# A change to a kernel

A Trainium2 kernel in raw Bass. Each change is traced through the code before it is run; then its result is given, and at the end why.

## The inputs

From the reference program:

~~~python
kernel_name = 'mk_flamingo_gated_d4_seqx_r8_41e615'
~~~

The reference program's inputs, by name, type and shape:

~~~text
x: float32 [4, 256, 256]
ctx_1024: float32 [4, 256, 128]
fside_BxSx2_0: float32 [4, 256, 2]
fside_BxS2xS2_0: float32 [4, 256, 256]
g_xattn: float32 [4]
g_ffn: float32 [4]
L0_xattn_in_proj_w: float32 [256, 128]
L0_xattn_conv_w: float32 [256, 4]
L0_xattn_conv_b: float32 [256]
L0_xattn_x_proj_w: float32 [40, 256]
L0_xattn_dt_proj_w: float32 [256, 8]
L0_xattn_dt_proj_b: float32 [256]
L0_xattn_A_log: float32 [256, 16]
L0_xattn_D: float32 [256]
L0_ffn_A: float32 [8, 64, 256]
L0_ffn_B: float32 [8, 256, 64]
L0_ffn_Wr: float32 [8, 256]
L0_ffn_br: float32 [8]
L1_xattn_Wq: float32 [256, 2048]
L1_xattn_Wk: float32 [128, 2048]
L1_xattn_Wv: float32 [128, 2048]
L1_xattn_Wo: float32 [2048, 256]
L1_xattn_gq: float32 [128]
L1_xattn_gk: float32 [128]
L1_ffn_w_gate: float32 [1024, 256]
L1_ffn_w_up: float32 [1024, 256]
L1_ffn_w_down: float32 [256, 1024]
L2_xattn_Wq: float32 [256, 256]
L2_xattn_Wkv: float32 [128, 512]
L2_xattn_Wout: float32 [256, 256]
L2_xattn_bout: float32 [256]
L2_ffn_gate_w: float32 [8, 256]
L2_ffn_w_up: float32 [8, 1024, 256]
L2_ffn_w_down: float32 [8, 256, 512]
L3_ffn_gate_w: float32 [256, 768]
L3_ffn_up_w: float32 [256, 768]
L3_ffn_down_w: float32 [768, 256]
L3_ffn_gate_scale: float32 [768]
L3_ffn_up_scale: float32 [768]
L3_ffn_down_scale: float32 [256]
~~~

## The kernel

This version passes the check below. Parts that the changes do not touch are left out, as marked.

~~~python
from contextlib import ExitStack
import numpy as np
import concourse.bass as bass
from concourse import mybir
ALU = mybir.AluOpType
ACT = mybir.ActivationFunctionType
AX = mybir.AxisListType
F32 = mybir.dt.float32
BF16 = mybir.dt.bfloat16
F16 = mybir.dt.float16
P = 128
NB, SEQ, DM = 4, 256, 256
NT = NB * SEQ // P
NTOK = NB * SEQ
# ... lines 15 to 19 left out
SORTED = (2 * NTOK + 8 * (P - 1)) // P * P
STAGES = (0, 1, 2, 3, 4, 5, 6, 7)
def await_count(engine, semaphore, value):
    if isinstance(value, int) and value <= 0:
        return
    engine.wait_ge(semaphore, value)
class Core:
    def __init__(self, nc, ctx, dram):
        self.nc, self.dram = nc, dram
        sb = lambda name, shape, dt=F32: ctx.enter_context(nc.sbuf_tensor(name, shape, dt))
        self.X = sb("X", [P, NT, DM])
        self.xn = sb("xn", [P, NT, DM])
        self.xnT = sb("xnT", [P, DC, NTOK])
# ... lines 33 to 40 left out
        self.bank = ctx.enter_context(nc.psum_tensor("bank", [P, 8, HALF], F32))
        self.semaphores = []
        self.sorted_x = nc.dram_tensor("moe_sorted_x", [SORTED, DM], F32).ap()
# ... lines 44 to 67 left out
        return self.stack.__exit__(*e)
    def sb(self, name, shape, dt=F32):
        return self.stack.enter_context(self.nc.sbuf_tensor(f"{self.name}_{name}", shape, dt))
    def sem(self, name):
        self.core.semaphores.append(self.nc.alloc_semaphore(name=f"{self.name}_{name}"))
        return self.core.semaphores[-1]
    def norm_vector(self, dve):
        c = self.core
        halves = [range(h * NT // 2, (h + 1) * NT // 2) for h in range(2)]
        for tiles in halves:
            for t in tiles:
                dve.bn_stats(c.stats[:, t, :], c.X[:, t, :]).then_inc(self.stats_done, 1)
            for t in tiles:
                dve.wait_ge(self.stats_done, t + 1)
                dve.bn_aggr(c.meanvar[:, t, :], c.stats[:, t, :]).then_inc(self.aggr_done, 1)
        for h, tiles in enumerate(halves):
            cols = slice(tiles[0], tiles[-1] + 1)
            dve.wait_ge(self.root_done, h + 1)
            dve.reciprocal(c.rstd[:, cols], c.rstd[:, cols]).then_inc(self.rstd_done, 1)
            dve.wait_ge(self.rstd_done, h + 1)
            for t in tiles:
                dve.tensor_scalar(c.xn[:, t, :], c.X[:, t, :], c.meanvar[:, t, 0:1], c.rstd[:, t:t + 1],
                                  ALU.subtract, ALU.mult).then_inc(self.xn_ready, 1)
    def norm_tensor(self, pe):
        c = self.core
        for t in range(NT):
            pe.wait_ge(self.xn_ready, t + 1)
            for k in range(DC):
                last = pe.transpose(c.bank[:, 2 * k + t // 4, (t % 4) * P:(t % 4 + 1) * P],
                                    c.xn[:, t, k * P:(k + 1) * P], c.ident[:, :])
            last.then_inc(self.turned, 1)
    def norm_root(self, act):
        c = self.core
        for h in range(2):
            cols = slice(h * NT // 2, (h + 1) * NT // 2)
            act.wait_ge(self.aggr_done, (h + 1) * NT // 2)
            act.activation(c.rstd[:, cols], c.meanvar[:, cols, 1], ACT.Sqrt, bias=c.eps[:, 0:1]).then_inc(self.root_done, 1)
    def norm_bring(self, act):
        c = self.core
        for h in range(2):
            act.wait_ge(self.turned, 4 * (h + 1))
            for k in range(DC):
                act.copy(c.xnT[:, k, h * HALF:(h + 1) * HALF], c.bank[:, 2 * k + h, :]).then_inc(self.xnT_ready, 1)
    def norm_scalar(self, act):
        self.norm_root(act)
        self.norm_bring(act)
def stage_store(core):
    nc, d = core.nc, core.dram
    with core.stage("store") as s:
        stored = s.sem("stored")
        with nc.Block() as block:
            @block.sync
            def _(sp):
                sp.dma_start(d["out"].rearrange("(t p) d -> p t d", p=P), core.X[:, :, :]).then_inc(stored, 16)
                sp.wait_ge(stored, 16)
def stage_ssm(core):
    nc, d = core.nc, core.dram
    NS, TAPS, DR = 16, 4, 8
    CC = 2
    PAD = TAPS - 1
    XR = 2 * NS + DR
    NROW = 4
    STEPS = CC * NS
    LOG1P = (-0.22763299, 0.33254349, -0.49999199, 1.0)
    with core.stage("ssm") as s:
        w_in, ctxT = s.sb("w_in", [P, CC * P]), s.sb("ctxT", [P, NTOK])
        widths = (TAPS, 1, 1, 1, NS, XR)
        chan = s.sb("chan", [P, CC, sum(widths)])
        starts = np.cumsum((0,) + widths).tolist()
        conv_w, conv_b, dt_b, skip, a_log, w_x = (chan[:, :, a:a + w] for a, w in zip(starts, widths))
        raw_gates = s.sb("raw_gates", [P, 8])
        a_neg = s.sb("a_neg", [P, CC, NS])
        w_dt2 = s.sb("w_dt2", [XR, CC * P])
        skip_diag = s.sb("skip_diag", [P, CC, P])
        select3 = s.sb("select3", [96, NS * P], BF16)
        padded = s.sb("padded", [P, CC, NB, SEQ + PAD])
        conv = s.sb("conv", [P, CC, NTOK])
        u, delta, du, positive = (s.sb(n, [P, CC, NTOK]) for n in ("u", "delta", "du", "positive"))
        x_rows = s.sb("x_rows", [XR, NTOK])
        rest = s.sb("rest", [2 * NS, NTOK])
        mid = s.sb("mid", [2 * NS, NTOK], BF16)
        parts = s.sb("parts", [96, NTOK], BF16)
        b_row = s.sb("b_row", [P, NROW, NTOK])
        drive = s.sb("drive", [P, 2, NTOK])
        state = s.sb("state", [P, 2, NTOK])
        seen = s.sb("seen", [P, 2, NTOK])
        small, is_small = s.sb("small", [P, CC, NTOK]), s.sb("is_small", [P, CC, NTOK], mybir.dt.uint8)
        series = conv
        silu_z = s.sb("silu_z", [P, NT, DM])
        b_spill = nc.dram_tensor("ssm_b_spill", [NS, NTOK], F32).ap()
        names = ("w_s", "x_s", "s_s", "gates_s", "set_up", "blank_set",
                 "in_done", "pad_ready", "padded_zero", "conv_done", "u_ready", "rows_done", "rows_ready",
# ... lines 160 to 172 stand in the diff
                sp.dma_start(w_in[:, :], d["l0x_in"]).then_inc(S["w_s"], 16)
                sp.dma_start(ctxT[:, :], d["ctxT"]).then_inc(S["w_s"], 16)
                sp.dma_start(chan[:, :, :], d["l0x_chan"].rearrange("(c p) k -> p c k", p=P)).then_inc(S["w_s"], 16)
                sp.dma_start(w_dt2[2 * NS:XR, :], d["l0x_dt2"]).then_inc(S["w_s"], 16)
                for j, g in enumerate(("g_xattn", "g_ffn")):
                    sp.dma_start(raw_gates[:, 4 * j:4 * j + 4], d[g].partition_broadcast(P)).then_inc(S["gates_s"], 16)
                sp.dma_start(core.ident[:, :], d["ident"]).then_inc(S["x_s"], 16)
                sp.dma_start(core.X[:, :, :], d["x"].rearrange("(t p) d -> p t d", p=P)).then_inc(S["x_s"], 16)
                sp.dma_start(select3[:, :], d["select3"][:, NS * P:2 * NS * P]).then_inc(S["s_s"], 16)
                sp.dma_start(core.identh[:, :], d["identh"]).then_inc(S["s_s"], 16)
                sp.wait_ge(S["blank_set"], 1)
                sp.dma_start(core.sorted_x.rearrange("(i p) n -> p i n", p=P),
                             core.blank[:, :].unsqueeze(1).to_broadcast([P, SORTED // P, DM])).then_inc(core.sorted_zero, 16)
                sp.wait_ge(S["rows_ready"], 1)
                sp.dma_start(b_spill, x_rows[0:NS, :]).then_inc(S["b_spilled"], 16)
                sp.wait_ge(S["b_spilled"], 16)
                for n in range(NS):
                    if n >= NROW:
                        sp.wait_ge(S["drive_ready"], CC * (n - NROW + 1))
                    sp.dma_start(b_row[:, n % NROW, :], b_spill[n, :].partition_broadcast(P)).then_inc(b_in[n % NROW], 16)
            @block.tensor
            def _(pe):
                pe.wait_ge(S["w_s"], 4 * 16)
                for k in range(CC):
                    for h in range(2):
                        last = pe.matmul(bank[:, 2 * k + h, :], w_in[:, k * P:(k + 1) * P],
                                         ctxT[:, h * HALF:(h + 1) * HALF], start=True, stop=True)
                    last.then_inc(S["in_done"], 1)
                pe.wait_ge(S["u_ready"], CC)
                for h in range(2):
                    for k in range(CC):
                        last = pe.matmul(bank[0:XR, 4 + h, :], w_x[:, k, :], u[:, k, h * HALF:(h + 1) * HALF],
                                         start=k == 0, stop=k == CC - 1)
                last.then_inc(S["rows_done"], 1)
                pe.wait_ge(S["rows_ready"], 1)
                for k in range(CC):
                    for h in range(2):
                        last = pe.matmul(bank[:, 2 * k + h, :], w_dt2[2 * NS:XR, k * P:(k + 1) * P],
                                         x_rows[2 * NS:XR, h * HALF:(h + 1) * HALF], start=True, stop=True)
                    last.then_inc(S["dt2_done"], 1)
                pe.wait_ge(S["diag_ready"], CC)
                pe.wait_ge(S["parts_ready"], 1)
                for k in range(CC):
                    for h in range(2):
                        pe.matmul(bank[:, 4 + 2 * k + h, :], skip_diag[:, k, :], u[:, k, h * HALF:(h + 1) * HALF],
                                  start=True, stop=False, skip_group_check=True)
                pe.wait_ge(S["s_s"], 2 * 16)
                pe.wait_ge(S["abs_done"], CC)
# ... lines 221 to 234 stand in the diff
                    last.then_inc(S["summed"], 1)
                pe.wait_ge(S["x_s"], 2 * 16)
                c_rows(0)
                for n in range(NS):
                    gather(CC * n)
                    if n + 1 < NS:
                        c_rows(n + 1)
                    gather(CC * n + 1)
                for t in range(NT):
                    b, h = t // 2, t % 2
                    if t % 4 == 0:
                        pe.wait_ge(S["y_ready"], 3 + t // 4)
                    if t >= 4:
                        pe.wait_ge(S["added"], t - 3)
                    for k in range(CC):
                        last = pe.transpose(bank[:, t % 4, k * P:(k + 1) * P],
                                            seen[:, k, b * SEQ + h * P:b * SEQ + (h + 1) * P], core.ident[:, :])
                    last.then_inc(S["y_turned"], 1)
            @block.scalar
            def _(act):
                act.wait_ge(S["padded_zero"], 1)
                for k in range(CC):
                    act.wait_ge(S["in_done"], k + 1)
                    for h in range(2):
                        last = act.copy(padded[:, k, 2 * h:2 * h + 2, PAD:PAD + SEQ],
                                        bank[:, 2 * k + h, :].rearrange("p (b n) -> p b n", b=2))
                    last.then_inc(S["pad_ready"], 1)
                for k in range(CC):
                    act.wait_ge(S["conv_done"], k + 1)
                    act.activation(u[:, k, :], conv[:, k, :], ACT.Silu, bias=conv_b[:, k, :]).then_inc(S["u_ready"], 1)
                act.wait_ge(S["set_up"], 2)
                s.norm_root(act)
                act.wait_ge(S["rows_done"], 1)
                act.copy(two(x_rows[:, :]), bank[0:XR, 4:6, :]).then_inc(S["rows_ready"], 1)
                act.wait_ge(S["rows_ready"], 1)
                act.copy(parts[0:2 * NS, :], x_rows[0:2 * NS, :]).then_inc(S["parts_hi"], 1)
                act.wait_ge(S["w_s"], 4 * 16)
                act.preload_act_table_set("natural_log_exp_and_others")
                act.activation(a_neg[:, :, :], a_log[:, :, :], ACT.Exp).then_inc(S["a_exp"], 1)
                for k in range(CC):
                    act.wait_ge(S["dt2_done"], k + 1)
                    act.activation(two(delta[:, k, :]), bank[:, 2 * k:2 * k + 2, :], ACT.Abs, bias=dt_b[:, k, :]
                                   ).then_inc(S["abs_done"], 1)
                    act.wait_ge(S["abs_done"], k + 1)
                    act.activation(small[:, k, :], delta[:, k, :], ACT.Exp, scale=-1.0).then_inc(S["e_ready"], 1)
                for k in range(CC):
                    act.wait_ge(S["e_ready"], k + 1)
                    act.activation(delta[:, k, :], small[:, k, :], ACT.Ln, bias=1.0).then_inc(S["soft"], 1)
                    act.activation(two(positive[:, k, :]), bank[:, 2 * k:2 * k + 2, :], ACT.Relu, bias=dt_b[:, k, :]
                                   ).then_inc(S["positive_ready"], 1)
                act.wait_ge(S["a_ready"], 1)
                act.wait_ge(S["banks_zero"], 1)
                def decays(m):
                    n, k = m // CC, m % CC
                    if n == 0:
                        act.wait_ge(S["delta_ready"], k + 1)
                    for h in range(2):
                        i = 2 * m + h
                        if i >= 2:
                            act.wait_ge(S["scanned"], i - 1)
                        act.activation(batches(bank[:, h, :])[:, :, 1:SEQ], batches(delta[:, k, h * HALF:(h + 1) * HALF])[:, :, 1:SEQ],
                                       ACT.Exp, scale=a_neg[:, k, n:n + 1]).then_inc(S["decay_ready"], 1)
                for m in range(STEPS):
                    decays(m)
                act.wait_ge(s.xn_ready, NT)
                act.activation(silu_z[:, :, :], core.xn[:, :, :], ACT.Silu).then_inc(S["silu_z_done"], 1)
                act.wait_ge(S["gates_s"], 2 * 16)
                act.activation(core.gates[:, :], raw_gates[:, :], ACT.Tanh).then_inc(S["silu_z_done"], 1)
            @block.gpsimd
            def _(pool):
                pool.memset(padded[:, :, :, 0:PAD], 0.0).then_inc(S["padded_zero"], 1)
                pool.memset(core.blank[:, :], 0.0).then_inc(S["blank_set"], 1)
                pool.wait_ge(S["w_s"], 4 * 16)
                pool.wait_ge(S["x_s"], 2 * 16)
                for k in range(CC):
                    pool.tensor_scalar(skip_diag[:, k, :], core.ident[:, :], skip[:, k, :], None, ALU.mult
                                       ).then_inc(S["diag_ready"], 1)
                for k in range(CC):
                    pool.wait_ge(S["e_ready"], k + 1)
                    pool.tensor_scalar(is_small[:, k, :], small[:, k, :], 1.0 / 16, None, ALU.is_lt).then_inc(S["small_known"], 1)
                for k in range(CC):
                    pool.wait_ge(S["delta_ready"], k + 1)
                    pool.tensor_tensor(du[:, k, :], delta[:, k, :], u[:, k, :], ALU.mult).then_inc(S["du_ready"], 1)
                pool.wait_ge(S["du_ready"], CC)
                def drives(m):
                    n, k = m // CC, m % CC
                    if k == 0:
                        pool.wait_ge(b_in[n % NROW], 16 * (n // NROW + 1))
# ... lines 323 to 330 stand in the diff
                def chain(ins):
                    steps[0] += 1
                    ins.then_inc(S["step"], 1)
                    dve.wait_ge(S["step"], steps[0])
                dve.memset(core.ones[:, :], 1.0).then_inc(S["set_up"], 1)
                dve.memset(core.eps[:, :], LN_EPS).then_inc(S["set_up"], 1)
                dve.wait_ge(S["w_s"], 4 * 16)
                dve.wait_ge(S["padded_zero"], 1)
                for k in range(CC):
                    dve.wait_ge(S["pad_ready"], k + 1)
                    out = conv[:, k, :].rearrange("p (b n) -> p b n", b=NB)
                    tap = lambda j: padded[:, k, :, j:j + SEQ]
                    chain(dve.tensor_scalar(out, tap(0), conv_w[:, k, 0:1], None, ALU.mult))
                    for j in range(1, TAPS):
                        ins = dve.scalar_tensor_tensor(out, tap(j), conv_w[:, k, j:j + 1], out, ALU.mult, ALU.add)
                        if j < TAPS - 1:
                            chain(ins)
                    ins.then_inc(S["conv_done"], 1)
                dve.wait_ge(S["x_s"], 2 * 16)
                s.norm_vector(dve)
                dve.wait_ge(S["parts_hi"], 1)
                chain(dve.tensor_tensor(rest[:, :], x_rows[0:2 * NS, :], parts[0:2 * NS, :], ALU.subtract))
                chain(dve.tensor_copy(mid[:, :], rest[:, :]))
                dve.tensor_copy(parts[2 * NS:4 * NS, :], mid[:, :])
                dve.tensor_tensor(parts[4 * NS:6 * NS, :], rest[:, :], mid[:, :], ALU.subtract).then_inc(S["parts_ready"], 1)
                dve.wait_ge(S["a_exp"], 1)
                dve.tensor_scalar(a_neg[:, :, :], a_neg[:, :, :], -1.0, None, ALU.mult).then_inc(S["a_ready"], 1)
                for k in range(CC):
                    dve.wait_ge(S["e_ready"], k + 1)
                    chain(dve.tensor_scalar(series[:, k, :], small[:, k, :], LOG1P[0], None, ALU.mult))
                    for c in LOG1P[1:]:
                        chain(dve.scalar_tensor_tensor(series[:, k, :], series[:, k, :], c, small[:, k, :], ALU.add, ALU.mult))
                    dve.wait_ge(S["small_known"], k + 1)
                    dve.wait_ge(S["soft"], k + 1)
                    chain(dve.copy_predicated(delta[:, k, :], is_small[:, k, :], series[:, k, :]))
                    dve.wait_ge(S["positive_ready"], k + 1)
                    dve.tensor_tensor(delta[:, k, :], positive[:, k, :], delta[:, k, :], ALU.add).then_inc(S["delta_ready"], 1)
                    if k == 0:
                        dve.wait_ge(S["positive_ready"], CC)
                        dve.memset(bank[:, 0:2, 0:HALF].rearrange("p h (b n) -> p h b n", n=SEQ)[:, :, :, 0:1], 0.0
                                   ).then_inc(S["banks_zero"], 1)
                def scan(m):
# ... lines 373 to 379 stand in the diff
                        dve.tensor_tensor_scan(state[:, k, half], bank[:, h, :], drive[:, k, half], 0.0,
                                               ALU.mult, ALU.add).then_inc(S["scanned"], 1)
                def see(m):
                    n, k = m // CC, m % CC
                    dve.wait_ge(S["scanned"], 2 * m + 2)
                    dve.wait_ge(S["c_done"], n + 1)
                    if m >= 2:
                        dve.wait_ge(S["summed"], m - 1)
                    dve.tensor_tensor(two(seen[:, k, :]), two(state[:, k, :]), bank[:, 2:4, :], ALU.mult
                                      ).then_inc(S["seen_ready"], 1)
# ... lines 390 to 397 stand in the diff
                    z = silu_z[:, :, :].rearrange("p (b c) n -> p c b n", c=CC)[:, k, :, :]
                    for h in range(2):
                        dve.tensor_tensor(batches(seen[:, k, h * HALF:(h + 1) * HALF]), batches(bank[:, 4 + 2 * k + h, :]),
                                          z[:, 2 * h:2 * h + 2, :], ALU.mult).then_inc(S["y_ready"], 1)
                for t in range(NT):
                    dve.wait_ge(S["y_turned"], t + 1)
                    dve.scalar_tensor_tensor(core.X[:, t, :], bank[:, t % 4, 0:DM], gate, core.X[:, t, :],
                                             ALU.mult, ALU.add).then_inc(S["added"], 1)
def one_hot_max(dve, s, chain, e, m, rank8, rank, top, hot):
    wide = lambda a: a.unsqueeze(2).to_broadcast([P, NT, 8])
    chain(dve.tensor_tensor(rank, e, wide(m), ALU.is_equal))
    chain(dve.tensor_tensor(rank, rank, rank8, ALU.mult))
    chain(dve.tensor_reduce(top, rank, AX.X, ALU.max))
    chain(dve.tensor_tensor(hot, rank, wide(top), ALU.is_equal))
def stage_lora_moe(core):
    nc, d = core.nc, core.dram
    NE, RANK = 8, 64
    ER = NE * RANK
    JC = ER // P
    with core.stage("lora") as s:
        wA, wB, wR = s.sb("wA", [P, DC, ER]), s.sb("wB", [P, JC, DM]), s.sb("wR", [P, DC, NE])
        bias, rank8 = s.sb("bias", [P, NE]), s.sb("rank8", [P, NE])
        lg, e8, rank, hot = (s.sb(n, [P, NT, NE]) for n in ("lg", "e8", "rank", "hot"))
        m1, emax, top, total, coef = (s.sb(n, [P, NT]) for n in ("m1", "emax", "top", "total", "coef"))
        hm = s.sb("hm", [P, 2, ER])
        hmT = s.sb("hmT", [P, 2, JC, P])
        loaded, logits, shifted, exps, chained, coefs = (s.sem(n) for n in (
            "loaded", "logits", "shifted", "exps", "chained", "coefs"))
        h_done, masked, h_turned, hT_ready, out_done, added = (s.sem(n) for n in (
            "h_done", "masked", "h_turned", "hT_ready", "out_done", "added"))
        bank = core.bank
        lgp = bank[:, 4, 0:NT * NE].rearrange("p (t e) -> p t e", e=NE)
        gate = core.gates[:, 4:5]
        with nc.Block() as block:
            @block.sync
            def _(sp):
                sp.dma_start(wR[:, :, :], d["l0_Wr"].rearrange("(c p) e -> p c e", p=P)).then_inc(loaded, 16)
                sp.dma_start(bias[:, :], d["l0_br"].partition_broadcast(P)).then_inc(loaded, 16)
                sp.dma_start(rank8[:, :], d["rank8"]).then_inc(loaded, 16)
                sp.dma_start(wA[:, :, :], d["l0_A"].rearrange("(c p) e -> p c e", p=P)).then_inc(loaded, 16)
                sp.dma_start(wB[:, :, :], d["l0_B"].rearrange("(c p) e -> p c e", p=P)).then_inc(loaded, 16)
            @block.tensor
            def _(pe):
                s.norm_tensor(pe)
                pe.wait_ge(loaded, 5 * 16)
                pe.wait_ge(s.xnT_ready, 4)
                for t in range(NT):
                    for c in range(DC):
                        last = pe.matmul(lgp[:, t, :], core.xnT[:, c, t * P:(t + 1) * P], wR[:, c, :],
                                         start=c == 0, stop=c == DC - 1)
                last.then_inc(logits, 1)
                def hidden(t):
                    if t >= 2:
                        pe.wait_ge(masked, t - 1)
                    for c in range(DC):
                        last = pe.matmul(bank[:, t % 2, :], core.xnT[:, c, t * P:(t + 1) * P], wA[:, c, :],
                                         start=c == 0, stop=c == DC - 1)
                    last.then_inc(h_done, 1)
                def turn(t):
                    pe.wait_ge(masked, t + 1)
                    if t >= 2:
                        pe.wait_ge(hT_ready, t - 1)
                    for j in range(JC):
                        last = pe.transpose(bank[:, 2 + t % 2, j * P:(j + 1) * P], hm[:, t % 2, j * P:(j + 1) * P],
                                            core.ident[:, :])
                    last.then_inc(h_turned, 1)
                def out(t):
                    pe.wait_ge(hT_ready, t + 1)
                    if t >= 2:
                        pe.wait_ge(added, t - 1)
                    for j in range(JC):
                        last = pe.matmul(bank[:, 5 + t % 2, 0:DM], hmT[:, t % 2, j, :], wB[:, j, :],
                                         start=j == 0, stop=j == JC - 1)
                    last.then_inc(out_done, 1)
                hidden(0)
                for t in range(NT):
                    if t + 1 < NT:
                        hidden(t + 1)
                    turn(t)
                    if t >= 1:
# ... lines 478 to 490 left out
            def _(dve):
# ... lines 492 to 511 left out
                def add(t):
                    dve.wait_ge(out_done, t + 1)
                    dve.scalar_tensor_tensor(core.X[:, t, :], bank[:, 5 + t % 2, 0:DM], gate, core.X[:, t, :],
                                             ALU.mult, ALU.add).then_inc(added, 1)
# ... lines 516 to 526 left out
def stage_attention_16(core):
# ... lines 528 to 534 left out
    with core.stage("a16") as s:
        ctxT, ctx_nat = s.sb("ctxT", [P, NTOK]), s.sb("ctx_nat", [P, NT, CTX])
# ... lines 537 to 540 left out
        keys, wvo = s.sb("keys", [P, NH, NTOK]), s.sb("wvo", [P, NH, DM])
# ... lines 542 to 553 left out
        names = ("gain_done", "k_done", "k_squared", "k_sums", "k_logs", "k_rows", "key_ready", "vo_done", "vo_ready",
                 "added", "q_done", "q_squared", "q_ready", "q_sums", "q_logs", "q_factors", "s_done", "top", "bias_ready",
                 "exp_done", "inv_ready", "p_ready", "p_turned", "hi_ready", "pT_ready", "row_topped", "sum_done",
                 "scale_step", "c_scaled", "c_hi_ready", "c_split", "mix_done", "mixT_ready", "out_done")
        S = {n: s.sem(n) for n in names}
        bank = core.bank
        gate = core.gates[:, 1:2]
        with nc.Block() as block:
# ... lines 562 to 588 left out
            def _(pe):
# ... lines 590 to 707 left out
                pe.wait_ge(S["added"], 1)
# ... lines 709 to 828 left out
            def _(dve):
# ... lines 830 to 896 left out
                def add(m):
# ... lines 898 to 903 left out
                    last.then_inc(S["added"], 1)
# ... lines 905 to 917 left out
def stage_bitnet(core):
# ... lines 919 to 924 left out
    with core.stage("bit") as s:
# ... lines 926 to 934 left out
        xqT = s.sb("xqT", [P, DC, NTOK], BF16)
# ... lines 936 to 951 left out
        h_done, h_read, fq_ready, fq_turned, fqT_ready, out_done, added = (s.sem(n) for n in (
            "h_done", "h_read", "fq_ready", "fq_turned", "fqT_ready", "out_done", "added"))
        bank = core.bank
        gate = core.gates[:, 5:6]
        half_bf = lambda b: bank[:, b, :].bitcast(BF16)
        with nc.Block() as block:
# ... lines 958 to 964 left out
            def _(pe):
# ... lines 966 to 1017 left out
                def down(t):
# ... lines 1019 to 1021 left out
                    else:
                        pe.wait_ge(added, t)
# ... lines 1024 to 1105 left out
            def _(dve):
# ... lines 1107 to 1148 left out
                def butterflies(t):
                    dve.wait_ge(h_done, 2 * t + 2)
                    f0, f1 = fly[:, 0, :], fly[:, 1, :]
                    pair = lambda a, m: a.rearrange("p (a two b) -> p a two b", two=2, b=m * P)
# ... lines 1153 to 1172 left out
                def add(t):
                    dve.wait_ge(out_done, t + 1)
                    dve.scalar_tensor_tensor(core.X[:, t, :], bank[:, 6, 0:DM], back2[:, t:t + 1], core.X[:, t, :],
                                             ALU.mult, ALU.add).then_inc(added, 1)
# ... lines 1177 to 1183 left out
def stage_attention_32(core):
# ... lines 1185 to 1204 left out
    with core.stage("a32") as s:
        ctxT, wq, wkv, wout = s.sb("ctxT", [P, NTOK]), s.sb("wq", [P, DC, DM]), s.sb("wkv", [P, 2 * DM]), s.sb("wout", [P, DC, DM])
# ... lines 1207 to 1217 left out
        q_stack, k_stack = s.sb("q_stack", [P, NQ, NTOK], F16), s.sb("k_stack", [P, NQ, NTOK], F16)
# ... lines 1219 to 1223 left out
        names = ("w_in", "pos_in", "step", "angles_ready", "trig_done", "tall_ready", "bounded", "scaled", "w_scaled", "ident16_ready",
# ... lines 1225 to 1227 left out
                 "inv_done", "attn_ready", "attn_turned", "attnT_ready", "out_done", "bias_added", "added")
        S = {n: s.sem(n) for n in names}
        placed = [s.sem(f"placed{k}") for k in range(NSH)]
        bank = core.bank
# ... lines 1232 to 1235 left out
        with nc.Block() as block:
            @block.sync
            def _(sp):
# ... lines 1239 to 1243 left out
                sp.dma_start(bout[:, :], d["l2x_bout"].partition_broadcast(P)).then_inc(S["w_in"], 16)
# ... lines 1245 to 1251 left out
            def _(pe):
# ... lines 1253 to 1390 left out
                for t in range(NT):
# ... lines 1392 to 1394 left out
                    if t >= 2:
                        pe.wait_ge(S["added"], t - 1)
# ... lines 1397 to 1502 left out
            def _(dve):
# ... lines 1504 to 1538 left out
                pairs = lambda a: a.rearrange("p t (k two) -> p t k two", two=2)
# ... lines 1540 to 1546 left out
                at = lambda a, e: a.rearrange("p (h n two) -> p h n two", two=2, n=HD // 2)[:, :, :, e]
                def rotate(t):
# ... lines 1549 to 1552 left out
                    for e in range(2):
                        last = dve.tensor_tensor(at(crossed[:, t % 2, :], e), at(bank[:, t % 2, :], 1 - e),
                                                 wide(sin8[:, t, :].rearrange("p (n two) -> p n two", two=2)[:, :, e]), ALU.mult)
# ... lines 1556 to 1600 left out
                for t in range(NT):
                    dve.wait_ge(S["out_done"], t + 1)
                    dve.scalar_tensor_tensor(core.X[:, t, :], bank[:, 2 + t % 2, 0:DM], gate, core.X[:, t, :],
                                             ALU.mult, ALU.add).then_inc(S["added"], 1)
def stage_moe(core):
# ... lines 1606 to 1608 left out
    NTILE = (2 * NTOK + NE * (P - 1)) // P
    NSLOT = NTILE * P
    XBUF, YBUF = 3, 3
    with core.stage("moe") as s:
# ... lines 1613 to 1618 left out
        before, ones_h = s.sb("before", [P, P], BF16), s.sb("ones_h", [P, P], BF16)
# ... lines 1620 to 1630 left out
        sorted_y = nc.dram_tensor("moe_sorted_y", [NSLOT, DM], F32).ap()
# ... lines 1632 to 1636 left out
        x_turned, xT_ready, up_done, silu_done, mixed, a_turned, aT_ready, down_done, y_ready = (s.sem(n) for n in (
            "x_turned", "xT_ready", "up_done", "silu_done", "mixed", "a_turned", "aT_ready", "down_done", "y_ready"))
        fetched = [s.sem(f"fetched{t}") for t in range(NT)]
        added = s.sem("added")
        bank = core.bank
# ... lines 1642 to 1645 left out
        with nc.Block() as block:
            @block.sync
            def _(sp):
# ... lines 1649 to 1659 left out
                def store(i):
                    sp.wait_ge(y_ready, i + 1)
# ... lines 1662 to 1672 left out
            def _(pe):
# ... lines 1674 to 1721 left out
                def down(i):
                    e = experts[i]
                    pe.wait_ge(aT_ready, i + 1)
                    if i >= 2:
                        pe.wait_ge(y_ready, i - 1)
# ... lines 1727 to 1794 left out
            def _(dve):
# ... lines 1796 to 1845 left out
                def bring_y(i):
# ... lines 1847 to 1849 left out
                    dve.tensor_copy(y[:, i % YBUF, :], bank[:, 6 + i % 2, 0:DM]).then_inc(y_ready, 1)
# ... lines 1851 to 1856 left out
                for k in range(2):
                    for t in range(NT):
                        if k == 0:
                            dve.wait_ge(fetched[t], 2 * 16)
                        else:
                            dve.wait_ge(added, t + 1)
                        dve.scalar_tensor_tensor(core.X[:, t, :], back[:, t, k, :], share[:, k, t:t + 1], core.X[:, t, :],
                                                 ALU.mult, ALU.add).then_inc(added, 1)
def stage_smooth_quant(core):
# ... lines 1866 to 1868 left out
    with core.stage("sq") as s:
        wide = lambda r: CHUNKS[r] * P
        w_nat = [s.sb("w_nat", [P, NT, DM]), s.sb("ctx_nat", [P, NT, CTX])]
        w_turn = [s.sb("w_turn", [P, DC, NTOK]), s.sb("ctx_turn", [P, 1, NTOK])]
# ... lines 1873 to 1886 left out
        w_scale_row = [s.sb(f"w_scale_row{r}", [P, NTOK]) for r in range(2)]
        xq = [s.sb(f"xq{r}", [P, NT, wide(r)], BF16) for r in range(2)]
        wq = [s.sb(f"wq{r}", [P, NT, wide(r)], BF16) for r in range(2)]
        xqT = [s.sb(f"xqT{r}", [P, CHUNKS[r], NTOK], BF16) for r in range(2)]
        wqT = [s.sb(f"wqT{r}", [P, CHUNKS[r], NTOK], BF16) for r in range(2)]
# ... lines 1892 to 1894 left out
        w_in, c_in, step = s.sem("w_in"), s.sem("c_in"), s.sem("step")
# ... lines 1896 to 1904 left out
        bank = core.bank
# ... lines 1906 to 1910 left out
        with nc.Block() as block:
            @block.sync
            def _(sp):
                sp.dma_start(w_turn[0][:, :, :], d["l3x_wT"].rearrange("(c p) n -> p c n", p=P)).then_inc(w_in, 16)
                sp.dma_start(w_nat[0][:, :, :], d["l3x_w"].rearrange("(t p) n -> p t n", p=P)).then_inc(w_in, 16)
                sp.dma_start(w_turn[1][:, :, :], d["ctxT"].rearrange("(c p) n -> p c n", p=P)).then_inc(c_in, 16)
                sp.dma_start(w_nat[1][:, :, :], d["ctx"].rearrange("(t p) n -> p t n", p=P)).then_inc(c_in, 16)
# ... lines 1918 to 1982 left out
            def _(pool):
                for r in range(2):
                    pool.wait_ge((w_in, c_in)[r], 2 * 16)
# ... lines 1986 to 1992 left out
            def _(dve):
# ... lines 1994 to 2002 left out
                def quantised(r, turned_x):
# ... lines 2004 to 2013 left out
                    if r == 0:
                        dve.wait_ge(c_in, 2 * 16)
# ... lines 2016 to 2065 left out
def stage_fp8_ffn(core):
# ... lines 2067 to 2072 left out
    with core.stage("fp8") as s:
# ... lines 2074 to 2079 left out
        x_hi, x_lo = s.sb("x_hi", [P, DC, NTOK], F16), s.sb("x_lo", [P, DC, NTOK], F16)
# ... lines 2081 to 2083 left out
        f_parts = [s.sb(f"f_part{i}", [P, JC, NTOK], BF16) for i in range(3)]
# ... lines 2085 to 2090 left out
        gate_up, silu_done, fused, out_done, times, added = (s.sem(n) for n in (
            "gate_up", "silu_done", "fused", "out_done", "times", "added"))
        bank = core.bank
# ... lines 2094 to 2099 left out
        with nc.Block() as block:
            @block.sync
            def _(sp):
# ... lines 2103 to 2106 left out
                sp.dma_start(ds[:, :], d["l3_down_scale"].partition_broadcast(P)).then_inc(scales, 16)
# ... lines 2108 to 2189 left out
            def _(dve):
# ... lines 2191 to 2230 left out
                for t in range(NT):
                    dve.wait_ge(out_done, t // 2 + 1)
                    if t >= 2:
                        dve.wait_ge(added, t - 1)
# ... lines 2235 to 2237 left out
                    dve.scalar_tensor_tensor(core.X[:, t, :], scaled[:, t % 2, :], gate, core.X[:, t, :],
                                             ALU.mult, ALU.add).then_inc(added, 1)
# ... lines 2240 to 2306 left out
def kernel(**inputs):
# ... lines 2308 to 2313 left out
    for group in (_layouts(_np, {k: _np.asarray(v) for k, v in inputs.items()}), _constants(_np)):
        for name, a in group.items():
            a = _np.ascontiguousarray(a)
            arrays[f"in_{name}_dram"] = a
            dram[name] = nc.dram_tensor(f"in_{name}_dram", a.shape, _mybir.dt.from_np(a.dtype), kind="ExternalInput").ap()
    dram["out"] = nc.dram_tensor("out_0_dram", (NTOK, DM), F32, kind="ExternalOutput").ap()
# ... lines 2320 to 2322 left out
~~~

## The check

Each version is built for the chip and then run in the instruction-level simulator with its race detector on. The run must end, and the outputs must be finite and agree with the reference within bounds. A version can fail by a data race, a semaphore race, a deadlock, NaN or inf, wrong values, a read of memory that it has not written, or a refusal by the build. The simulator fills memory that was never written with NaN and refuses most reads of bytes that still belong to an earlier tile.

## Change 1, to the kernel above

~~~diff
--- before.py
+++ after.py
@@ -160,13 +160,21 @@
                  "dt2_done", "abs_done", "e_ready", "positive_ready", "small_known", "delta_ready", "soft", "a_exp",
                  "a_ready", "step", "parts_hi", "banks_zero", "diag_ready", "b_spilled",
                  "parts_ready", "du_ready", "c_done", "decay_ready", "drive_ready", "scanned",
-                 "seen_ready", "summed", "silu_z_done", "y_ready", "y_turned", "added")
+                 "seen_ready", "pool_seen", "summed", "silu_z_done", "y_ready", "y_turned", "added")
         S = {n: s.sem(n) for n in names}
         b_in = [s.sem(f"b_in{r}") for r in range(NROW)]
         bank = core.bank
         gate = core.gates[:, 0:1]
         two = lambda a: a.rearrange("p (h n) -> p h n", h=2)
         batches = lambda a: a.rearrange("p (b n) -> p b n", n=SEQ)
+        by_pool = lambda m: m % 4 == 3
+        pool_seen = lambda m: (m + 1) // 4
+        dve_seen = lambda m: m + 1 - (m + 1) // 4
+        def wait_seen(engine, m):
+            if by_pool(m):
+                engine.wait_ge(S["pool_seen"], pool_seen(m))
+            else:
+                engine.wait_ge(S["seen_ready"], dve_seen(m))
         with nc.Block() as block:
             @block.sync
             def _(sp):
@@ -221,14 +229,15 @@
                 pe.wait_ge(S["positive_ready"], CC)
                 def c_rows(n):
                     if n >= 1:
-                        pe.wait_ge(S["seen_ready"], CC * n)
+                        wait_seen(pe, CC * n - 1)
+                        wait_seen(pe, CC * n - 2)
                     for h in range(2):
                         last = pe.matmul(bank[:, 2 + h, :], select3[:, n * P:(n + 1) * P],
                                          parts[:, h * HALF:(h + 1) * HALF], start=True, stop=True)
                     last.then_inc(S["c_done"], 1)
                 def gather(m):
                     k = m % CC
-                    pe.wait_ge(S["seen_ready"], m + 1)
+                    wait_seen(pe, m)
                     for h in range(2):
                         last = pe.matmul(bank[:, 4 + 2 * k + h, :], core.ident[:, :], seen[:, k, h * HALF:(h + 1) * HALF],
                                          start=False, stop=m >= STEPS - CC, skip_group_check=True)
@@ -323,8 +332,19 @@
                     if m >= 2:
                         pool.wait_ge(S["scanned"], 2 * m - 2)
                     pool.tensor_tensor(drive[:, k, :], du[:, k, :], b_row[:, n % NROW, :], ALU.mult).then_inc(S["drive_ready"], 1)
+                def see(m):
+                    n, k = m // CC, m % CC
+                    pool.wait_ge(S["scanned"], 2 * m + 2)
+                    pool.wait_ge(S["c_done"], n + 1)
+                    if m >= 2:
+                        pool.wait_ge(S["summed"], m - 1)
+                    pool.tensor_tensor(two(seen[:, k, :]), two(state[:, k, :]), bank[:, 2:4, :], ALU.mult
+                                       ).then_inc(S["pool_seen"], 1)
                 for m in range(STEPS):
                     drives(m)
+                    if m >= 2 and by_pool(m - 2):
+                        see(m - 2)
+                see(STEPS - 1)
             @block.vector
             def _(dve):
                 steps = [0]
@@ -373,7 +393,7 @@
                     k = m % CC
                     dve.wait_ge(S["drive_ready"], m + 1)
                     if m >= 2:
-                        dve.wait_ge(S["seen_ready"], m - 1)
+                        wait_seen(dve, m - 2)
                     for h in range(2):
                         half = slice(h * HALF, (h + 1) * HALF)
                         dve.wait_ge(S["decay_ready"], 2 * m + h + 1)
@@ -390,8 +410,8 @@
                 scan(0)
                 for m in range(1, STEPS):
                     scan(m)
-                    see(m - 1)
-                see(STEPS - 1)
+                    if not by_pool(m - 1):
+                        see(m - 1)
                 dve.wait_ge(S["silu_z_done"], 2)
                 for k in range(CC):
                     dve.wait_ge(S["summed"], STEPS - CC + k + 1)
~~~

### Trace

1. Hunks in order.
 - Names: `"pool_seen"` joins the list, so a semaphore `S["pool_seen"]` exists. Helpers `by_pool`, `pool_seen`, `dve_seen` and `wait_seen` are added. They touch no memory.
 - Tensor queue: `c_rows(n)` waits for steps 2n-1 and 2n-2 through `wait_seen`, and `gather(m)` waits for step m. Banks 2-3 are written by `c_rows`, banks 4-7 by `gather`.
 - Pool queue: a new `see(m)` reads `state[:, k, :]` (SBUF) and `bank[:, 2:4, :]`, writes `seen[:, k, :]` and increments `pool_seen`. It is called for m-2 inside the loop and for STEPS-1 after it.
 - Vector `scan(m)`: `wait_seen(dve, m - 2)` replaces the wait on `seen_ready`.
 - Vector loop: `see(m - 1)` is skipped where `by_pool(m - 1)`, and the last `see(STEPS - 1)` is removed.

2. Do the counts name the right increments? STEPS = CC * NS = 2 * 16 = 32, and `by_pool` holds for 3, 7, ..., 31, eight steps.
 - `pool_seen(3)` = 1, `pool_seen(7)` = 2, `pool_seen(31)` = 8.
 - `dve_seen(0)` = 1, `dve_seen(2)` = 3, `dve_seen(4)` = 5 - 1 = 4, `dve_seen(30)` = 31 - 7 = 24.
 The vector engine performs 32 - 8 = 24 steps, so each target equals the ordinal of its step on its own engine. Each semaphore has one incrementing queue. The arithmetic is sound.

3. Is every step performed exactly once? The vector loop runs m = 1..31 and covers m-1 = 0..30 except 3, 7, ..., 27. The pool loop calls `see(m - 2)` at m = 5 for step 3, at m = 9 for 7, and at m = 29 for 27. At m = 31, m-2 = 29 is not a pool step. The trailing `see(STEPS - 1)` does step 31, with `by_pool(31)` true. Nothing is missing or repeated.

4. Can the two queues wait on each other for ever? First pool step:
 - `drives(5)` waits `S["scanned"]` >= 8, which is steps 0 to 3 scanned, plus `b_in` for n = 2.
 - `see(3)` then waits `scanned` >= 8, `c_done` >= 2 and `summed` >= 2.
 - `c_done` 2 comes from `c_rows(1)`, which waits for steps 1 and 0, both vector steps.
 - `summed` 2 comes from `gather(1)`, issued after `c_rows(1)`, which waits for step 1.
 - On the vector queue, `scan(4)` waits for step 2, which `see(2)` supplied after `scan(3)`. `scan(5)` waits `pool_seen` >= 1.
 - `scan(4)` needs `drive_ready` 5 from `drives(4)`, ahead of `see(3)` on the pool queue, and `drives(4)` needs only `scanned` >= 6.
 No cycle appears. Middle trip, step 15: `drives(17)` waits `scanned` >= 32, steps 0 to 15; `see(15)` follows with `c_done` >= 8 and `summed` >= 14; `scan(17)` waits `pool_seen` >= 4. It has the same shape. Last: `see(31)` waits `scanned` >= 64, `c_done` >= 16 and `summed` >= 30, none of which needs step 31.

5. Is `seen` protected against overwrite? Step m reuses plane k = m % 2, last read by `gather(m - 2)`. `pool.wait_ge(S["summed"], m - 1)` requires m-1 gathers, the last being m-2. That line closes it. `state` plane k is rewritten by `scan(m + 2)`, which waits for step m through `wait_seen(dve, m - 2)` with its own index. `drive` has no new hazard, because `drives` still waits for the scan of step m-2.

6. Is banks 2-3 rewriting ordered? `c_rows(2)` overwrites what steps 2 and 3 read, and it waits `wait_seen(pe, 3)` and `wait_seen(pe, 2)`: `pool_seen` >= 1 and `seen_ready` >= 3. Both readers have finished before the matmul starts. Both waits are needed, and both are present.

7. Is the new instruction legal for its engine? The pool line is
 `pool.tensor_tensor(two(seen[:, k, :]), two(state[:, k, :]), bank[:, 2:4, :], ALU.mult`.
 `pool` is the argument of the `@block.gpsimd` function, so the engine is GPSIMD. Its second input is `bank`, declared as `nc.psum_tensor("bank", [P, 8, HALF], F32)`, with `bank = core.bank` in this stage. The slice 2:4 takes PSUM banks 2 and 3.
 The Trainium skill's page "PSUM — Partial Sum Buffer" states that GpSimd has no PSUM read or write port and that any GpSimd operation with a PSUM operand fails the back end's verifier, with the message "GPSIMD Instructions cannot access PSUM".

8. Did the earlier pool instructions already use PSUM, so that a path might exist? The printed ones work on `padded`, `core.blank`, `skip_diag`, `core.ident`, `is_small`, `small`, `du`, `delta`, `u`, `drive` and `b_row`. `padded`, `skip_diag`, `is_small`, `small`, `du`, `delta`, `u`, `drive` and `b_row` come from `s.sb`; the declarations of `core.blank` and `core.ident` are among the left-out lines. No printed pool line takes a slice of `bank`. The new operand is therefore the first PSUM access seen on that engine. The call names the engine outright through `pool`, so nothing in the code moves it to another engine.
 The rule depends on no schedule: the operand appears when `see(3)` is emitted at m = 5.

9. Would there be a further fault if the operand were accepted? Steps 2 and 3 both read `bank[:, 2:4, :]`. On the vector queue `see(2)` is issued after `scan(3)`, and `see(3)` on the pool waits for `scanned` >= 8, the completion of that scan. Nothing orders the two reads, so both engines could be reading banks 2 and 3 at once. The skill's collision rule covers the three engines with ports to PSUM; for a fourth without one it gives no case. This stays a possible second fault, behind the illegal operand.

10. Does the tail still see all of `seen`? The final vector writes to `seen` wait `summed` >= STEPS - CC + k + 1, that is 31 and 32. `gather(31)` waits `pool_seen` >= 8, so the step 31 value is summed before the plane is reused. The removed `see(STEPS - 1)` loses no needed wait.

11. Weighing. The count conversion, the step cover, the reuse of `seen` and `state`, the rewrite of banks 2-3 and the deadlock question all close. One fault is certain on every schedule: a GPSIMD `tensor_tensor` with a PSUM input. It should be met before any simulated instruction, as a refusal while the kernel is being built. The possible overlap of the reads in step 9 ranks behind it. The forecast is a build refusal.

Verdict before the run: the build refuses it (chance of passing: 3 in 100).

### Result

The version was refused by the build.

~~~text
ValueError: I-508 (InstTensorTensor): ins[1], tensor 'bank', is in PSUM, which the Pool engine (nc.gpsimd) cannot read or write, and the compiler refuses it. Issue this instruction on nc.vector or nc.scalar, or give it a tensor in SBUF
  line 2266, in build: steps[k](core)
  line 312, in stage_ssm: @block.gpsimd
  line 346, in _: see(m - 2)
  line 341, in see: pool.tensor_tensor(two(seen[:, k, :]), two(state[:, k, :]), bank[:, 2:4, :], ALU.mult
~~~

## Trying a fix

Step 7 found this: I-508 names `ins[1]`, tensor `bank`, in PSUM on Pool, reached from `see(m - 2)`. A repair must give the pool an SBUF copy of banks 2 and 3. The scalar queue can make it after the vector reader, which also settles step 9.

~~~diff
--- before.py
+++ after.py
@@ -154,4 +154,5 @@
         small, is_small = s.sb("small", [P, CC, NTOK]), s.sb("is_small", [P, CC, NTOK], mybir.dt.uint8)
         series = conv
+        c_row = positive[:, 0, :]
         silu_z = s.sb("silu_z", [P, NT, DM])
         b_spill = nc.dram_tensor("ssm_b_spill", [NS, NTOK], F32).ap()
@@ -161,5 +162,5 @@
                  "a_ready", "step", "parts_hi", "banks_zero", "diag_ready", "b_spilled",
                  "parts_ready", "du_ready", "c_done", "decay_ready", "drive_ready", "scanned",
-                 "seen_ready", "pool_seen", "summed", "silu_z_done", "y_ready", "y_turned", "added")
+                 "seen_ready", "pool_seen", "c_brought", "summed", "silu_z_done", "y_ready", "y_turned", "added")
         S = {n: s.sem(n) for n in names}
         b_in = [s.sem(f"b_in{r}") for r in range(NROW)]
@@ -304,6 +305,15 @@
                         act.activation(batches(bank[:, h, :])[:, :, 1:SEQ], batches(delta[:, k, h * HALF:(h + 1) * HALF])[:, :, 1:SEQ],
                                        ACT.Exp, scale=a_neg[:, k, n:n + 1]).then_inc(S["decay_ready"], 1)
+                def bring_c(m):
+                    wait_seen(act, m - 1)
+                    act.wait_ge(S["c_done"], m // CC + 1)
+                    if m >= 4:
+                        wait_seen(act, m - 4)
+                    act.copy(two(c_row), bank[:, 2:4, :]).then_inc(S["c_brought"], 1)
                 for m in range(STEPS):
                     decays(m)
+                    if m >= 1 and by_pool(m - 1):
+                        bring_c(m - 1)
+                bring_c(STEPS - 1)
                 act.wait_ge(s.xn_ready, NT)
                 act.activation(silu_z[:, :, :], core.xn[:, :, :], ACT.Silu).then_inc(S["silu_z_done"], 1)
@@ -336,8 +346,8 @@
                     n, k = m // CC, m % CC
                     pool.wait_ge(S["scanned"], 2 * m + 2)
-                    pool.wait_ge(S["c_done"], n + 1)
+                    pool.wait_ge(S["c_brought"], pool_seen(m))
                     if m >= 2:
                         pool.wait_ge(S["summed"], m - 1)
-                    pool.tensor_tensor(two(seen[:, k, :]), two(state[:, k, :]), bank[:, 2:4, :], ALU.mult
+                    pool.tensor_tensor(two(seen[:, k, :]), two(state[:, k, :]), two(c_row), ALU.mult
                                        ).then_inc(S["pool_seen"], 1)
                 for m in range(STEPS):
~~~

The pool now reads only SBUF. `positive[:, 0, :]` is free once both `delta_ready` waits in `decays` pass, so no space is added. `bring_c(3)` follows `decays(4)` and waits for `see(2)`, which needs nothing later from the scalar queue; `c_rows(2)` still waits for the pool, hence for the copy. Eight copies match `pool_seen` 1 to 8. The remaining risks are one more semaphore and a hidden ordering fault in the left-out lines. Chance of passing: 88 in 100.

The patched version passed the check.

The run confirms that the pool can take the C rows from an SBUF copy; on a chip the patched version was not run. The patch cures the fault and keeps the eight pool steps, at the price of eight scalar copies. The "must" in the try is too strong: the message also allows `nc.vector` to issue the product. `c_rows` still waits for the pool's product, although the copy alone would free banks 2 and 3. The explicit `c_done` and `m - 4` waits were not tested alone.

## Why change 1 failed

The memory of each operand decides the case: GPSIMD has no port to PSUM, as the skill page on PSUM cited in step 7 states. The operand is fixed while the program is emitted, so no wait or count matters. Before the change every `see` was a `dve` instruction, and VectorE may read PSUM; no printed pool instruction touched `bank`.

On a chip. The build refuses this version, so no program exists and nothing reaches a chip.

The trace in hindsight. Step 7 decided it.

Step 4 has two false details. "`drives(5)` waits `S["scanned"]` >= 8 … plus `b_in` for n = 2" is wrong: the `b_in` wait stands under `if k == 0`, and 5 % 2 = 1. "`drives(4)` needs only `scanned` >= 6" is wrong too: with k = 0 it also waits for `b_in[2]` at 16. That load has no `drive_ready` wait, since 2 < NROW, so the absence of a cycle stands.

Step 6 says of `c_rows(2)` that "Both waits are needed", which is false: `gather(2)` stands ahead of `c_rows(2)` on the tensor queue and has already waited `seen_ready` >= 3, so only the wait for step 3 adds anything there. The ordering of the rewrite stands.

Step 8's list of what the printed pool instructions work on leaves out `skip[:, k, :]`, which is read for `skip_diag`. It is a view of `chan`, made by `s.sb`, so the finding that no earlier printed pool operand was in PSUM stands.

The refused version never ran, so its deadlock argument and the unordered reads of step 9 were not tested as they stood. The patched version ran to its end with the same split of steps, a scalar copy between `c_rows` and each pool step, and no such pair: `bring_c` waits for the vector reader of the same rows, and Pool reads `c_row`.

To carry over. When an instruction is moved to another engine, check the memory space of each operand against what that engine can reach, before any counts.
